# A change to a kernel

A Trainium2 kernel in raw Bass. Each change is traced through the code before it is run; then its result is given, and at the end why.

## The inputs

From the reference program:

~~~python
kernel_name = 'mk_cond_seq_d1_seqx_r2_4bd396'
~~~

The reference program's inputs, by name, type and shape:

~~~text
x: float32 [8, 1024, 512]
cond_1024: float32 [8, 512]
L0_cond_Wqkv: float32 [512, 1536]
L0_cond_Wproj: float32 [512, 512]
L0_cond_bproj: float32 [512]
L0_cond_W1: float32 [512, 2048]
L0_cond_b1: float32 [2048]
L0_cond_W2: float32 [2048, 512]
L0_cond_b2: float32 [512]
L0_cond_g1: float32 [512]
L0_cond_be1: float32 [512]
L0_cond_g2: float32 [512]
L0_cond_be2: float32 [512]
L0_cond_Wada: float32 [512, 3072]
L0_cond_bada: float32 [3072]
~~~

## The kernel

This version passes the check below. Parts that the changes do not touch are left out, as marked.

~~~python
from contextlib import ExitStack
import concourse.bass as bass
from concourse import mybir
ALU = mybir.AluOpType
ACT = mybir.ActivationFunctionType
AX_X = mybir.AxisListType.X
F32 = mybir.dt.float32
F32R = mybir.dt.float32r
BF16 = mybir.dt.bfloat16
P = 128
EPS = 1e-5
MASKED = -1e30
LOWEST = -3e38
GH = 4
HALF = 512
NCH = 12
IT_STEPS = 24
BODY_STEPS = 48
ERING = 8
XB = 512
NXR = XB // P
AHEAD = 3
A_TURNS = 4
A_NV, A_NQK = 4, 8
# ... lines 25 to 43 stand in the diff
OUT_LAG = 3
ATT_AT, ATT_SPLIT_AT, BASE_AT = 0, 1, 4
PROJECT_AT = (5, 6)
RESIDUAL_AT = (6, 7)
STATS_AT, RSTD_AT, NORM_AT, TURN2_AT, REST_AT = 8, 9, 10, 11, 11
ROWS_HI_AT, ROWS_LO_AT = 12, 13
FINISH_AT = OUT_LAG - 1
PIECE_BODY = 13
PIECE_AT = {8: 0, 18: 1, 28: 2, 38: 3}
# ... lines 53 to 60 left out
def max_chunks():
    out = []
    for qt in range(8):
        for part in range(1 + qt // 4):
            k0 = HALF * part
            out.append((qt, part, k0, min(HALF, P * (qt + 1) - k0)))
    return out
CHUNKS = score_chunks()
MAXES = max_chunks()
# ... lines 70 to 80 stand in the diff
    eng.wait_ge(sem, value)
def build(nc, x, cond, Wqkv, Wproj, bproj, W1, b1, W2, b2, g1, be1, g2, be2, Wada, bada, out):
    B, T, D = x.shape
    H, HD = 16, 32
    F = W1.shape[1]
    KT = D // P
    FT = F // P
    ROWS = B * T
    QK3 = 3 * D
    SCALE = float(HD) ** -0.5
    VW = HD + 1
    IPB = H // GH
    NIT = B * IPB
    NU = NIT // 2
    NPAIR = 2 * NIT
    NXB = ROWS // XB
    NA = ROWS // RA
    NR = RA // P
    KTN = T // P
    assert NIT == NA == 32 and NXB == NU == 16 and KT == 4 and NR == 2 and T == 1024 and IPB == 4
    x_rows = x.rearrange("b t d -> (b t) d")
    out_rows = out.rearrange("b t d -> (b t) d")
    qk_dram = nc.dram_tensor("qk_split", (2, IPB, 2, P, ROWS), F32, kind="Internal").ap()
    v_dram = nc.dram_tensor("values", (ROWS, H, VW), F32, kind="Internal").ap()
# ... lines 105 to 107 left out
    with ExitStack() as keep:
        sems = {}
        def sem(name):
            if name not in sems:
                sems[name] = keep.enter_context(nc.semaphore(name))
            return sems[name]
# ... lines 114 to 125 left out
        power = sb(keep, "power", [P, NXR])
# ... lines 127 to 129 left out
        xin = sb(att, "xin", [P, NXR, D])
        xn = sb(att, "xn", [P, NXR, D])
        xm_h = sb(att, "xm_h", [P, KT, XB], F32R)
        xm, xm_l = sb_full_low(att, "xm", [P, KT, XB])
# ... lines 134 to 136 left out
        stats = sb(att, "stats", [P, NXR, 6])
        aggr = sb(att, "aggr", [P, NXR, 2])
        rstd = sb(att, "rstd", [P, NXR])
        veps = sb(att, "veps", [P, NXR])
        qk_hl = sb(att, "qk_hl", [P, QK_RING, 2, XB])
        vaug = sb(att, "vaug", [P, V_RING, H, VW])
# ... lines 143 to 145 left out
        qst = sb(att, "qst", [P, 4, T], F32R)
# ... lines 147 to 157 left out
        m_row = sb(att, "m_row", [GH * KTN, P], F32R)
# ... lines 159 to 194 left out
        m_loaded = [sem(f"m_loaded{s}") for s in range(2)]
        max_loaded = [sem(f"max_loaded{s}") for s in range(2)]
        v_loaded = [sem(f"v_loaded{s}") for s in range(2)]
        qk_stored = [sem(f"qk_stored{s}") for s in range(QK_RING)]
        v_stored = [sem(f"v_stored{s}") for s in range(V_RING)]
        o_stored = [sem(f"o_stored{s}") for s in range(2)]
        A_NLO = A_NQK
# ... lines 202 to 209 left out
        def past(eng, name):
            eng.sem_inc(sem(f"past_{name}"), 1)
        def group(u, ahead):
            i = u * 2 + ahead
            return i // IPB, i % IPB
        def step_of(s):
            return divmod(s, NCH)
        block = keep.enter_context(nc.Block())
        @block.sync
        def _(sp):
            sp.dma_start(csb[:, 0], cond).then_inc(sem("cond_loaded"), 16)
            sp.dma_start(bada_sb[:], bada.rearrange("(n d) -> n d", n=6).partition_broadcast(B))\
              .then_inc(sem("bada_loaded"), 16)
# ... lines 223 to 234 stand in the diff
                    for k in range(KT):
                        sp.dma_start(wqkv[:, k], wq_v[:, k]).then_inc(sem(f"wqkv_loaded{k}"), 16)
            def store_modulation(first, end):
                sp.wait_ge(sem("mod_ready"), end)
                past(sp, "sp")
# ... lines 240 to 256 stand in the diff
                past(sp, "sp")
                i = u * 2 + pair // 2 if pair >= 0 else u * 2 - 1
                b, hg = i // IPB, i % IPB
                cols = bass.ds(b * T + half * HALF, HALF)
                for hd in range(2):
                    h = hg * GH + 2 * (pair % 2) + hd
                    dst = o_dram[h, :, cols] if isinstance(u, int) else \
# ... lines 264 to 275 stand in the diff
                wait(sp, sem("scores_ready"), u * (8 * NCH) + (pair - 1) * (2 * NCH))
                past(sp, "sp")
                for hd in range(2):
                    j = 2 * (pair % 2) + hd
                    for tile, kind in ((kst, 1), (qst, 0)):
                        src = qk_dram[kind, hg] if isinstance(u, int) else \
                            qk_dram[kind, bass.ds(hg, 1)].rearrange("a s p r -> (a s) p r")
                        src = src[:, HD * j:HD * (j + 1), bass.ds(b * T, T)]
                        twice = ((0, 2, src), (2, 1, src[0])) if kind == 1 else ((1, 2, src), (0, 1, src[0]))
                        for first, n, what in twice:
                            sp.dma_start(tile[HD * first:HD * (first + n), j, :].bitcast(F32), what)\
                              .then_inc(qk_loaded[pair % 2], 16)
            def load_max(u, ahead):
                b, hg = group(u, ahead)
                for s in range(QK_RING):
                    sp.wait_ge(qk_stored[s], (b + 1) * (2 * A_NQK // QK_RING * 16))
                    past(sp, "sp")
                wait(sp, sem("max_formed"), u * (2 * NCH) + (ahead - 1) * NCH)
                past(sp, "sp")
                for tile, kind in ((kmx, 1), (qmx, 0)):
                    src = qk_dram[kind, hg, 0] if isinstance(u, int) else \
                        qk_dram[kind, bass.ds(hg, 1), 0].rearrange("a p r -> (a p) r")
                    sp.dma_start(tile[:, ahead % 2, :].bitcast(F32), src[:, bass.ds(b * T, T)])\
                      .then_inc(max_loaded[ahead % 2], 16)
            def load_v(u, ahead):
                b, hg = group(u, ahead)
                for s in range(V_RING):
                    sp.wait_ge(v_stored[s], (b + 1) * (2 * A_NV // V_RING * 16))
                    past(sp, "sp")
                wait(sp, sem("pv_done"), u * (4 * NCH) + (ahead - 1) * (2 * NCH))
                past(sp, "sp")
# ... lines 307 to 328 stand in the diff
                if isinstance(u, int) and u == NU - 1:
                    src = wp_v[:, 2 * q:2 * q + 2]
                    dst = wa[:, n].rearrange("p (k d) -> p k d", k=2)
                else:
                    src = w1_v[:, bass.ds((u - PIECE_BODY) * 2 + q // 2, 1), q % 2].rearrange("p k f -> p (k f)")
                    dst = wa[:, bass.ds(n, 1)].rearrange("p a f -> p (a f)")
                sp.dma_start(dst, src).then_inc(sem(f"w1p_loaded{q}"), 16)
            def body(u, with_a, with_ln, pieces):
                last = isinstance(u, int) and u == NU - 1
                for s in range(BODY_STEPS):
                    pair, c = step_of(s)
# ... lines 340 to 349 stand in the diff
                        load_v(u, h + 1)
                    if c in O_STORE_AT:
# ... lines 352 to 361 stand in the diff
            with sp.Fori(1, NU - AHEAD - 1) as u:
                body(u, True, True, 0)
            body(NU - AHEAD - 1, True, False, 0)
            with sp.Fori(NU - AHEAD, NU - 1) as u:
                body(u, False, False, 4)
            body(NU - 1, False, False, 2)
            o_store(NU - 1, 3, 1)
            for s in range(2):
# ... lines 370 to 374 left out
            def load_attended(u, parts=(0, 1)):
                rows = bass.ds(u * RA, RA)
                wait(sp, sem("att_ready"), u)
                o_v = o_dram.rearrange("(k j) c r -> j c k r", j=GH)
                r_v = r_dram.rearrange("(k j) r -> j k r", j=GH)
                for j in range(GH):
                    for part in parts:
                        src = o_v[j, 0:HD, :, rows] if part == 0 else \
                            r_v[j, :, rows].partition_broadcast(HD)
                        sp.dma_start(oin[HD * j:HD * (j + 1), part], src).then_inc(sem("o_loaded"), 16)
            def load_gate(dst, m, u, done):
                b = u // IPB
                src = mod_dram[m, b] if isinstance(u, int) else \
                    mod_dram[m, bass.ds(b, 1)].rearrange("a d -> (a d)")
                sp.dma_start(dst, src.partition_broadcast(P)).then_inc(done, 16)
            def load_x_gate(u):
                wait(sp, sem("x1_based"), u)
# ... lines 392 to 394 left out
                wait(sp, sem("turned2"), 2 * u)
                sp.dma_start(xc[:], x_rows[bass.ds(u * RA, RA)].rearrange("(r p) d -> p r d", p=P))\
                  .then_inc(sem("xc_loaded"), 16)
            def load_gate2(u, par):
                wait(sp, sem("y_added"), 2 * (u - 1) if not isinstance(u, int) or u > 0 else 0)
                load_gate(gate2[:, par], 5, u, sem("gate2_loaded"))
            def store_rows(u, par):
                sp.wait_ge(sem("y_added"), 2 * u + 2)
                sp.dma_start(out_rows[bass.ds(u * RA, RA)].rearrange("(r p) d -> p r d", p=P), x1[:, par])\
# ... lines 404 to 424 left out
            with sp.Fori(1, NA // 2 - 1) as uu:
# ... lines 426 to 433 left out
        def _(pe):
# ... lines 435 to 440 left out
            def modulation(first, end):
                for n in range(first, end + 1):
                    if n < end:
                        pe.wait_ge(sem(f"wada_loaded{n}"), 16)
                        wait(pe, sem("mod_ready"), n - 1)
# ... lines 446 to 456 left out
            def a_turn(ia, k, alone):
                bank = k % 2 if alone else 1
                if k == 0:
                    pe.wait_ge(sem("xn_ready"), ia + 1)
                wait(pe, sem("a_copied"), ia * A_N + k - int(alone))
                for r in range(NXR):
                    mm = pe.transpose(psA[:, bank, r * P:(r + 1) * P], xn[:, r, k * P:(k + 1) * P], ident[:])
                mm.then_inc(sem("a_formed"), 1)
            def a_item(ia, n, part, parts, alone):
                bank = n % 2 if alone else 1
                if part == 0:
                    if n == 0:
                        pe.wait_ge(sem("xm_hi"), ia + 1)
                        pe.wait_ge(sem("xm_lo_pool"), ia + 1)
                        pe.wait_ge(sem("xm_lo"), ia + 1)
                    wait(pe, sem("a_copied"), ia * A_N + A_TURNS + n - int(alone))
                for q in range(A_MM * part // parts, A_MM * (part + 1) // parts):
                    k = q // 3
                    ends = dict(start=(q == 0), stop=(q == A_MM - 1), skip_group_check=True)
                    if n < A_NV:
                        a, w = ((xm_h, wqkv_h), (xm_h, wqkv_l), (xm_l, wqkv_h))[q % 3]
                        mm = pe.matmul(psA[:, bank, :], a[:, k, n * P:(n + 1) * P], w[:, k, 2 * D:3 * D], **ends)
                    else:
                        m = n - A_NV
                        a, w = ((xm_h, wqkv_h), (xm_l, wqkv_h), (xm_h, wqkv_l))[q % 3]
                        mm = pe.matmul(psA[:, bank, :], w[:, k, m * P:(m + 1) * P], a[:, k, :], **ends)
                if part == parts - 1:
                    mm.then_inc(sem("a_formed"), 1)
            def max_item(u, ahead, n):
                i = u * 2 + ahead
                if n == 0:
                    pe.wait_ge(max_loaded[ahead % 2], (u + ahead // 2 + 1) * 32)
                    wait(pe, sem("m_turned"), i)
                wait(pe, sem("max_reduced"), i * NCH + n)
                qt, part, k0, w = MAXES[n]
                diag = k0 + w == P * (qt + 1)
                for h in range(GH):
                    rows = slice(HD * h, HD * (h + 1))
                    mm = pe.matmul(psS[:, h, 0:w], qmx[rows, ahead % 2, qt * P:(qt + 1) * P],
                                   kmx[rows, ahead % 2, k0:k0 + w], start=True, stop=True)
                if diag:
                    for h in range(GH):
                        mm = pe.matmul(psS[:, h, w - P:w], ident_b[:], mask_q[:], start=False, stop=True,
                                       skip_group_check=True)
                mm.then_inc(sem("max_formed"), 1)
            def max_turn(u, ahead):
                pe.wait_ge(sem("max_joined"), u * 2 + ahead + 1)
                pe.transpose(psS[0:GH * KTN, 0, 0:P], mxc[:].rearrange("p h t -> p (h t)"), ident[:])\
                  .then_inc(sem("max_turned"), 1)
            def scores(u, s, hd):
                pair, c = step_of(s)
                if c == 0 and hd == 0:
                    pe.wait_ge(qk_loaded[pair % 2], (u * 2 + pair // 2 + 1) * 128)
                    pe.wait_ge(m_loaded[pair % 2], (u * 2 + pair // 2 + 1) * 16)
                wait(pe, sem("exp_done"), (u * BODY_STEPS + s) * 2 + hd - 1)
                _, kt, q0, w = CHUNKS[c]
                j = 2 * (pair % 2) + hd
                pe.matmul(psT[:, hd, 0:w], kst[0:97, j, kt * P:(kt + 1) * P], qst[0:97, j, q0:q0 + w],
                          start=True, stop=True).then_inc(sem("scores_ready"), 1)
            def values(u, s):
                if s < 0:
                    u, s = u - 1, s + BODY_STEPS
                pair, c = step_of(s)
                g = u * 4 + pair
                if c == 0 and pair % 2 == 0:
                    pe.wait_ge(v_loaded[pair // 2], (u + 1) * 16)
                if c in (0, 4):
                    wait(pe, sem("o_copied"), g * 2 + c // 4)
                if c in DIAG:
                    pe.wait_ge(sem("masked"), g * len(DIAG) + DIAG.index(c) + 2)
                else:
                    pe.wait_ge(sem("exp_done"), (u * BODY_STEPS + s) * 2 + 4)
                past(pe, "pe")
                for d in range(2):
                    half, kt, q0, w = CHUNKS[c + d]
                    for hd in range(2):
                        j = 2 * (pair % 2) + hd
                        cols = slice(q0 - HALF * half, q0 - HALF * half + w)
                        mm = pe.matmul(psO[64 * hd:64 * hd + VW, cols], vst[:, pair // 2, kt, VW * j:VW * (j + 1)],
# ... lines 536 to 560 stand in the diff
                    a_turn(ia, k, True)
                for n in range(A_ITEMS):
                    a_item(ia, n, 0, 1, True)
                    if ia == AHEAD - 1:
                        if n == 0:
                            pe.wait_ge(sem("coef_ready"), 2)
                            pe.wait_ge(sem("masks_ready"), 1)
                        max_item(0, 0, n)
                if ia == 0:
                    modulation(2, 6)
# ... lines 571 to 583 stand in the diff
                wait(pe, sem("y2_done"), 2 * (u - 1) + r + 1 if not isinstance(u, int) or u > 0 else 0)
                n = 0
                for k in range(KT):
                    for a, w in ((a_h, wp_h), (a_h, wp_l), (a_l, wp_h)):
                        mm = pe.matmul(psP[:, r, :], a[:, par, k, r * P:(r + 1) * P], w[:, k, :],
                                       start=(n == 0), stop=(n == 3 * KT - 1))
                        n += 1
                mm.then_inc(sem("projected"), 1)
# ... lines 592 to 599 left out
            def hidden(u, par, m):
                if m == 0:
                    pe.wait_ge(sem("rows_lo"), u + 1)
                wait(pe, sem("gelu_done"), u * FT + m - 3)
# ... lines 604 to 610 left out
            def mlp_out(u, m):
                if isinstance(u, int) and u == 0 and m % 2 == 0:
                    pe.wait_ge(sem("w2_lo"), m // 2 + 1)
                pe.wait_ge(sem("h_lo"), u * FT + m + 1)
                for r in range(NR):
                    if m == 0:
                        wait(pe, sem("gated2"), 2 * u - 1 + r if not isinstance(u, int) or u > 0 else 0)
                    for n, (a, w) in enumerate(((h_h, w2_h), (h_h, w2_l), (h_l, w2_h))):
# ... lines 619 to 622 left out
            def rows(u, par, prepare):
                for m in range(FT):
                    hidden(u, par, m)
                    if prepare:
                        if m in PROJECT_AT:
                            project(u + 1, 1 - par, PROJECT_AT.index(m))
# ... lines 629 to 632 left out
                    elif not (isinstance(u, int) and u == 0):
# ... lines 634 to 640 left out
            with pe.Fori(1, NA // 2 - 1) as uu:
# ... lines 642 to 648 left out
        def _(act):
# ... lines 650 to 654 left out
            def a_modulate(ia, k, alone):
                b = ia // 2
                act.wait_ge(sem("a_formed"), ia * A_N + k + 1)
                ca, cb = (coef[:, w, b, k:k + 1] if isinstance(ia, int) else
                          coef[:, w, bass.ds(b, 1), k] for w in (0, 1))
                act.activation(xm[:, k, :], psA[:, k % 2 if alone else 1, :], ACT.Identity, scale=ca, bias=cb)\
                   .then_inc(sem("a_copied"), 1)
            def a_copy(ia, n, alone):
                if n < A_NV:
                    wait(act, v_stored[n % V_RING], (ia * (A_NV // V_RING) + n // V_RING) * 16)
                    dst = vaug[:, n % V_RING, :, 0:HD]
                    src = psA[:, n % 2 if alone else 1, :].rearrange("p (h c) -> p h c", c=HD)
                else:
                    m = n - A_NV
                    wait(act, qk_stored[m % QK_RING], (ia * (A_NQK // QK_RING) + m // QK_RING) * 16)
                    dst, src = qk_hl[:, m % QK_RING, 1], psA[:, n % 2 if alone else 1, :]
                act.wait_ge(sem("a_formed"), ia * A_N + A_TURNS + n + 1)
                act.activation(dst, src, ACT.Copy).then_inc(sem("a_copied"), 1)
            def exps(u, s):
                c = s % NCH
                w = CHUNKS[c][3]
                wait(act, sem("pv_done"), u * BODY_STEPS + s - ERING + 1)
                for hd in range(2):
                    act.wait_ge(sem("scores_ready"), (u * BODY_STEPS + s) * 2 + hd + 1)
                    act.activation(e[:, s % ERING, hd, 0:w], psT[:, hd, 0:w], ACT.Exp, scale=SCALE)\
                       .then_inc(sem("exp_done"), 1)
            def o_copy(u, pair, half):
                g = u * 4 + pair
                wait(act, o_stored[half], g * 32)
                act.wait_ge(sem("pv_done"), g * NCH + (4 if half == 0 else NCH))
                act.activation(o_sb[0:64 + VW, half, :], psO[0:64 + VW, :], ACT.Copy).then_inc(sem("o_copied"), 1)
            def piece_high(u, q):
                n = (u - PIECE_BODY) * 4 + q
# ... lines 688 to 703 stand in the diff
                        piece_high(u, PIECE_AT[s])
            for k in range(KT):
                act.wait_ge(sem(f"wqkv_loaded{k}"), 16)
                act.activation(wqkv_h[:, k, :], wqkv[:, k, :], ACT.Copy).then_inc(sem("wqkv_hi"), 1)
            act.wait_ge(sem("coef_ready"), 1)
            act.wait_ge(sem("ones_set"), V_RING)
            for ia in range(AHEAD):
                for k in range(A_TURNS):
# ... lines 712 to 723 stand in the diff
            for n in range(W2_PIECES):
                if n == 0:
                    act.wait_ge(sem("sums_loaded"), 16)
                if n == 2:
                    act.wait_ge(sem("o_loaded"), 8 * 16)
                act.dma_start(w2_piece(w2_full, n), w2_piece(w2_v, n)).then_inc(sem(f"w2_loaded{n}"), 16)
            def modulate2(u, par):
                b = u // IPB
                for n in range(2):
                    act.wait_ge(sem("turned2"), 2 * u + n + 1)
                    for k in range(2):
                        kk = 2 * n + k
                        ca, cb = (coef[:, w, b, kk:kk + 1] if isinstance(u, int) else
                                  coef[:, w, bass.ds(b, 1), kk] for w in (2, 3))
# ... lines 738 to 740 left out
            def gelu(u, m):
                wait(act, sem("mlp_done"), u * FT + m - 3)
# ... lines 743 to 754 left out
            with act.Fori(1, NA // 2 - 1) as uu:
# ... lines 756 to 760 left out
        def _(dve):
# ... lines 762 to 784 left out
                        dve.tensor_scalar(coef[:, 2 * c + w, :, k], turned[:, scale, k, :], 1.0,
                                          gb[:, 2 * c + w, k:k + 1], ALU.add, ALU.mult).then_inc(sem("coef_step"), 1)
                dve.wait_ge(sem("coef_step"), 2 * KT * (c + 1))
                dve.tensor_tensor(coef[:, 2 * c + 1].rearrange("p b k -> p k b"),
                                  coef[:, 2 * c + 1].rearrange("p b k -> p k b"), turned[:, shift], ALU.add)\
                   .then_inc(sem("coef_ready"), 1)
            modulation(0, 2)
            dve.wait_ge(sem("small_loaded"), 5 * 16)
            coefficients(0, 0, 1)
# ... lines 794 to 800 stand in the diff
                    dve.wait_ge(sem("ln_stats"), ia * NXR + r + 1)
                    past(dve, "dve")
                    dve.bn_aggr(aggr[:, r], stats[:, r]).then_inc(sem("ln_aggr"), 1)
                dve.wait_ge(sem("ln_aggr"), ia * NXR + NXR)
                dve.tensor_scalar_add(veps[:], aggr[:, :, 1], EPS).then_inc(sem("ln_veps"), 1)
            def normalise(ia, r):
                dve.wait_ge(sem("ln_rstd"), ia + 1)
                wait(dve, sem("a_formed"), ia * A_N - A_ITEMS)
                a = dve.tensor_scalar(xn[:, r], xin[:, r], aggr[:, r, 0:1], rstd[:, r:r + 1],
                                      ALU.subtract, ALU.mult)
                if r == NXR - 1:
                    a.then_inc(sem("xn_ready"), 1)
            def layer_norm(ia):
                for r in range(NXR):
                    ln_stats(ia, r)
                ln_aggregate(ia)
                for r in range(NXR):
                    normalise(ia, r)
            def a_split(ia):
                dve.wait_ge(sem("a_copied"), ia * A_N + A_TURNS)
                wait(dve, sem("a_formed"), ia * A_N)
                dve.tensor_copy(xm_h[:], xm[:]).then_inc(sem("xm_hi"), 1)
            def a_split_low(ia):
                k = slice(KT // 2, KT)
                dve.wait_ge(sem("xm_hi"), ia + 1)
                dve.tensor_tensor(xm_l[:, k], xm[:, k], xm_h[:, k].bitcast(F32), ALU.subtract)\
                   .then_inc(sem("xm_lo"), 1)
            def a_high(ia, n):
                if n >= A_NV:
                    m = n - A_NV
                    dve.wait_ge(sem("a_copied"), ia * A_N + A_TURNS + n + 1)
                    dve.tensor_copy(qk_hl[:, m % QK_RING, 0].bitcast(F32R), qk_hl[:, m % QK_RING, 1])\
                       .then_inc(sem("qk_hi"), 1)
            def max_item(u, ahead, n):
                i = u * 2 + ahead
                qt, part, _, w = MAXES[n]
                if n == 0:
                    wait(dve, sem("max_joined"), i)
                dve.wait_ge(sem("max_formed"), i * NCH + n + 1)
                dve.tensor_reduce(mx[:, part, :, qt], psS[:, :, 0:w], AX_X, ALU.max).then_inc(sem("max_reduced"), 1)
            def max_join(u, ahead):
# ... lines 842 to 847 stand in the diff
                dve.tensor_copy(m_row[:], psS[0:GH * KTN, 0, 0:P]).then_inc(sem("m_turned"), 1)
            def body(u, with_a, with_ln):
# ... lines 850 to 865 stand in the diff
                        ln_stats(u + AHEAD + 1, LN_STATS_AT.index(s))
                    if with_ln and s == LN_AGGR_AT:
                        ln_aggregate(u + AHEAD + 1)
                    if with_ln and s in LN_NORM_AT:
                        normalise(u + AHEAD + 1, LN_NORM_AT.index(s))
            layer_norm(0)
            for ia in range(AHEAD):
                a_split(ia)
                a_split_low(ia)
                for n in range(A_ITEMS):
                    if n == 3:
                        layer_norm(ia + 1)
                    a_high(ia, n)
                    if ia == AHEAD - 1:
                        if n == 0:
                            dve.wait_ge(sem("mx_set"), 1)
                        max_item(0, 0, n)
                if ia == 0:
# ... lines 884 to 891 stand in the diff
            body(NU - AHEAD - 1, True, False)
            with dve.Fori(NU - AHEAD, NU - 1) as u:
                body(u, False, False)
            body(NU - 1, False, False)
            dve.wait_ge(sem("sums_loaded"), 16)
            dve.reciprocal(x1[:, 1], x1[:, 0]).then_inc(sem("sums_inverted"), 1)
            def attended(u, par):
                dve.wait_ge(sem("o_loaded"), 8 * 16 * (u + 1))
                wait(dve, sem("hidden_ready"), (u - 1) * FT if not isinstance(u, int) or u > 1 else 0)
# ... lines 901 to 915 left out
            def residual(u, par, r):
                dve.wait_ge(sem("projected"), u * NR + r + 1)
                wait(dve, sem("y_added"), 2 * (u - 1) + r - 1)
                dve.tensor_tensor(tmp[:, r], psP[:, r], gate1[:], ALU.mult).then_inc(sem("gated"), 1)
                dve.wait_ge(sem("gated"), u * NR + r + 1)
                if r == 0:
                    dve.wait_ge(sem("xc_based"), u + 1)
                    wait(dve, sem(f"out_stored{par}"), (u // 2) * 16 if isinstance(u, int) else u * 8 - 8 * par)
# ... lines 924 to 928 left out
            def deviation(u):
                for r in range(NR):
                    dve.wait_ge(sem("ln2_stats"), u * NR + r + 1)
                    past(dve, "dve")
# ... lines 933 to 958 left out
            def finish(u, par):
                dve.wait_ge(sem("mlp_done"), (u + 1) * FT)
                for r in range(NR):
                    wait(dve, sem("x1_step"), u * NR + r + 1)
# ... lines 963 to 968 left out
            def prepare_step(u, par, m):
# ... lines 970 to 975 left out
                if m in RESIDUAL_AT:
                    residual(u, par, RESIDUAL_AT.index(m))
# ... lines 978 to 989 left out
            def rows(u, par, prepare):
                for m in range(FT):
                    hidden_high(u, m)
                    if m == FINISH_AT and not (isinstance(u, int) and u == 0):
# ... lines 994 to 1000 left out
            with dve.Fori(1, NA // 2 - 1) as uu:
# ... lines 1002 to 1007 left out
        def _(pool):
# ... lines 1009 to 1017 left out
            for r in range(V_RING):
                pool.memset(vaug[:, r, :, HD:VW], 1.0).then_inc(sem("ones_set"), 1)
# ... lines 1020 to 1026 left out
            def a_split(ia):
                pool.wait_ge(sem("xm_hi"), ia + 1)
                low(xm_l[:, 0:KT // 2], xm[:, 0:KT // 2], xm_h[:, 0:KT // 2]).then_inc(sem("xm_lo_pool"), 1)
            def a_low(ia, n):
                if n >= A_NV:
                    m = n - A_NV
                    pool.wait_ge(sem("qk_hi"), ia * A_NQK + m + 1)
                    pool.tensor_tensor(qk_hl[:, m % QK_RING, 1].bitcast(F32R), qk_hl[:, m % QK_RING, 1],
                                       qk_hl[:, m % QK_RING, 0], ALU.subtract).then_inc(sem("a_lo_done"), 1)
            def mask(u, s):
                if s % NCH in DIAG:
                    pool.wait_ge(sem("exp_done"), (u * BODY_STEPS + s) * 2 + 2)
                    past(pool, "pool")
                    at = e[:, s % ERING, :, 0:P]
                    pool.affine_select(out=at, in_=at, compare_op=ALU.is_ge, fill=0.0, base=0,
                                       pattern=[[0, 2], [1, P]], channel_multiplier=-1).then_inc(sem("masked"), 1)
            def piece_low(u, q, part):
                n = (u - PIECE_BODY) * 4 + q
                cols = slice(part * 512, (part + 1) * 512)
                pool.wait_ge(sem("w1p_hi"), n + 1)
                low(wa_l[:, bass.ds(n, 1), cols], wa[:, bass.ds(n, 1), cols], wa_h[:, bass.ds(n, 1), cols])\
                    .then_inc(sem("w1p_lo"), 1)
# ... lines 1049 to 1056 stand in the diff
                        a_rstd(u + AHEAD + 1)
                    for part in range(2):
                        q = PIECE_AT.get(s - PIECE_LOW_LAG - 2 * part)
                        if q is not None and q < pieces:
                            piece_low(u, q, part)
            a_rstd(0)
            for ia in range(AHEAD):
                a_split(ia)
                for n in range(A_ITEMS):
# ... lines 1066 to 1071 stand in the diff
            body(NU - AHEAD - 1, True, False, 0)
            with pool.Fori(NU - AHEAD, NU - 1) as u:
                body(u, False, False, 4)
            body(NU - 1, False, False, 2)
            def w2_split(n):
                pool.wait_ge(sem(f"w2_loaded{n}"), 16)
                pool.tensor_scalar(w2_piece(w2_h, n), w2_piece(w2_full, n), 1.0, 1.0, ALU.mult, ALU.mult)\
                    .then_inc(sem("w2_hi"), 1)
                pool.wait_ge(sem("w2_hi"), n + 1)
# ... lines 1081 to 1098 left out
            with pool.Fori(1, NA - 1) as u:
# ... lines 1100 to 1106 left out
def kernel(**inputs):
# ... lines 1108 to 1119 left out
    for i, (shape, dtype) in enumerate(_OUTS):
# ... lines 1121 to 1126 left out
~~~

## The check

Each version is built for the chip and then run in the instruction-level simulator with its race detector on. The run must end, and the outputs must be finite and agree with the reference within bounds. A version can fail by a data race, a semaphore race, a deadlock, NaN or inf, wrong values, a read of memory that it has not written, or a refusal by the build. The simulator fills memory that was never written with NaN and refuses most reads of bytes that still belong to an earlier tile.

## Change 1, to the kernel above

~~~diff
--- before.py
+++ after.py
@@ -25,19 +25,19 @@
 A_ITEMS = A_NV + A_NQK
 A_N = A_TURNS + A_ITEMS
 A_MM = 12
-A_FIRST, A_STEPS = 8, 3
+A_LENGTHS = (3, 3, 4) * 4
 A_STORE_LAG = 2
 QK_RING = 4
-V_RING = 2
-TURN_AT = (0, 1, 2, 3)
-SPLIT_HI_AT, SPLIT_LO_AT = 5, 6
-LOAD_X_AT = 4
-LN_STATS_AT, LN_AGGR_AT, LN_NORM_AT = (26, 27, 28, 29), 31, (38, 39, 40, 41)
+V_RING = 4
+TURN_AT = (40, 41, 42, 43)
+SPLIT_HI_AT, SPLIT_LO_AT = 44, 45
+LOAD_X_AT = (5, 7, 9, 11)
+LN_STATS_AT, LN_AGGR_AT, LN_NORM_AT = (20, 22, 24, 26), 28, (32, 34, 36, 38)
 MAX_AT = {r: (1, (r + 5) // 2) for r in range(1, 18, 2)} | {r: (2, (r - 19) // 2) for r in (19, 21, 23)}
 MAX_EARLY = 3
-JOIN_AT = 18
-PLACE_AT = 20
-LOAD_MAX_AT, LOAD_V_AT = 2, 4
+JOIN_AT, MAX_TURN_AT = 18, 19
+PLACE_AT = {20: 0, 21: 1}
+LOAD_MAX_AT, LOAD_V_AT = 8, 16
 O_COPY_AT = {6: (0, 0), 2: (1, 1)}
 O_STORE_AT = {7: (0, 0), 3: (1, 1)}
 RA = 256
@@ -70,11 +70,14 @@
 DIAG = [c for c, (_, kt, q0, _) in enumerate(CHUNKS) if q0 == P * kt]
 assert len(CHUNKS) == len(MAXES) == NCH
 def item_at(s):
-    n, part = divmod(s - A_FIRST, A_STEPS)
-    return (n, part) if 0 <= n < A_ITEMS else None
+    for n, length in enumerate(A_LENGTHS):
+        if s < length:
+            return n, s, length
+        s -= length
+    return None
 def item_ended(s):
-    n, part = divmod(s - A_FIRST, A_STEPS)
-    return n if part == A_STEPS - 1 and 0 <= n < A_ITEMS else None
+    at = item_at(s) if s >= 0 else None
+    return at[0] if at and at[1] == at[2] - 1 else None
 def wait(eng, sem, value):
     if isinstance(value, int) and value <= 0:
         return
@@ -223,12 +226,13 @@
             for n, v in enumerate((g1, be1, g2, be2)):
                 sp.dma_start(gb[:, n], v).then_inc(sem("small_loaded"), 16)
             sp.dma_start(b1c[:], b1).then_inc(sem("small_loaded"), 16)
-            def load_x(ia):
-                wait(sp, sem("xn_ready"), ia)
-                past(sp, "sp")
-                sp.dma_start(xin[:], x_rows[bass.ds(ia * XB, XB)].rearrange("(r p) d -> p r d", p=P))\
-                  .then_inc(sem("x_loaded"), 16)
-            load_x(0)
+            def load_x(ia, r):
+                if r == 0:
+                    wait(sp, sem("xn_ready"), ia)
+                    past(sp, "sp")
+                sp.dma_start(xin[:, r], x_rows[bass.ds(ia * XB + r * P, P)]).then_inc(sem(f"x_loaded{r}"), 16)
+            for r in range(NXR):
+                load_x(0, r)
             for n in range(6):
                 sp.dma_start(wada[:, n], wa_v[:, :, n * D:(n + 1) * D]).then_inc(sem(f"wada_loaded{n}"), 16)
                 if n == 1:
@@ -240,17 +244,11 @@
                 sp.dma_start(mod_dram[first:end].rearrange("n b d -> b n d"), mod[:, first:end])\
                   .then_inc(sem("mod_stored"), 16)
             def a_store(ia, n):
-                if n < A_NV:
-                    sp.wait_ge(sem("a_copied"), ia * A_N + A_TURNS + n + 1)
-                    past(sp, "sp")
-                    sp.dma_start(v_dram[bass.ds(ia * XB + n * P, P)].rearrange("p h c -> p (h c)"),
-                                 vaug[:, n % V_RING].rearrange("p h c -> p (h c)")).then_inc(v_stored[n % V_RING], 16)
-                else:
-                    m = n - A_NV
-                    sp.wait_ge(sem("a_lo_done"), ia * A_NLO + m + 1)
-                    past(sp, "sp")
-                    sp.dma_start(qk_dram[m // IPB, m % IPB, :, :, bass.ds(ia * XB, XB)].rearrange("a p r -> p a r"),
-                                 qk_hl[:, m % QK_RING]).then_inc(qk_stored[m % QK_RING], 16)
+                m = n - A_NV
+                sp.wait_ge(sem("a_lo_done"), ia * A_NLO + m + 1)
+                past(sp, "sp")
+                sp.dma_start(qk_dram[m // IPB, m % IPB, :, :, bass.ds(ia * XB, XB)].rearrange("a p r -> p a r"),
+                             qk_hl[:, m % QK_RING]).then_inc(qk_stored[m % QK_RING], 16)
             def o_store(u, pair, half):
                 g = u * 4 + pair
                 sp.wait_ge(sem("o_copied"), g * 2 + half + 1)
@@ -264,12 +262,14 @@
                         o_dram[bass.ds(h, 1), :, cols].rearrange("a c r -> (a c) r")
                     sp.dma_start(dst, o_sb[64 * hd:64 * hd + VW, half, :]).then_inc(o_stored[half], 16)
             store_modulation(0, 2)
-            load_x(1)
-            for n in range(A_ITEMS):
+            for r in range(NXR):
+                load_x(1, r)
+            for n in range(A_NV, A_ITEMS):
                 a_store(0, n)
             store_modulation(2, 6)
-            load_x(2)
-            for n in range(A_ITEMS):
+            for r in range(NXR):
+                load_x(2, r)
+            for n in range(A_NV, A_ITEMS):
                 a_store(1, n)
             def load_qk(u, pair):
                 b, hg = group(u, pair // 2)
@@ -307,22 +307,16 @@
                 src = v_dram[bass.ds(b * T, T)].rearrange("(k p) h c -> p k (h c)", p=P)
                 sp.dma_start(vst[:, ahead % 2], src[:, :, bass.ds(hg * (GH * VW), GH * VW)])\
                   .then_inc(v_loaded[ahead % 2], 16)
-            def place_max(u, pair):
-                sp.wait_ge(sem("m_turned"), u * 2 + pair // 2 + 1)
-                past(sp, "sp")
-                s = pair % 2
-                sp.dma_start(qst[96:97, 2 * s:2 * s + 2, :].rearrange("a j t -> a (j t)").bitcast(F32),
-                             m_row[16 * s:16 * s + 16, :].bitcast(F32)).then_inc(m_loaded[s], 16)
             sp.wait_ge(sem("mod_stored"), 32)
             sp.wait_ge(sem("mod_turned"), 6)
             load_max(0, 0)
             load_qk(0, 0)
             load_max(0, 1)
             load_v(0, 0)
-            load_x(AHEAD)
-            for n in range(A_ITEMS):
+            for r in range(NXR):
+                load_x(AHEAD, r)
+            for n in range(A_NV, A_ITEMS):
                 a_store(AHEAD - 1, n)
-            place_max(0, 0)
             def load_piece(u, q):
                 n = (u - PIECE_BODY) * 4 + q
                 sp.wait_ge(sem("a_formed"), NXB * A_N)
@@ -340,10 +334,6 @@
                     h, r = divmod(s, IT_STEPS)
                     if c == 0 and not (last and pair == 3):
                         load_qk(u, pair + 1)
-                        if pair % 2 == 0:
-                            place_max(u, pair + 1)
-                    if r == PLACE_AT and not (last and h == 1):
-                        place_max(u, 2 * h + 2)
                     if r == LOAD_MAX_AT and not last:
                         load_max(u, h + 2)
                     if r == LOAD_V_AT and not (last and h == 1):
@@ -352,10 +342,10 @@
                         back, half = O_STORE_AT[c]
                         if not (isinstance(u, int) and u == 0 and pair < back):
                             o_store(u, pair - back, half)
-                    if with_a and item_ended(s - A_STORE_LAG) is not None:
+                    if with_a and (item_ended(s - A_STORE_LAG) or 0) >= A_NV:
                         a_store(u + AHEAD, item_ended(s - A_STORE_LAG))
-                    if with_ln and s == LOAD_X_AT:
-                        load_x(u + AHEAD + 1)
+                    if with_ln and s in LOAD_X_AT:
+                        load_x(u + AHEAD + 1, LOAD_X_AT.index(s))
                     if s in (1, 2, 3, 4) and s - 1 < pieces:
                         load_piece(u, s - 1)
             body(0, True, True, 0)
@@ -536,25 +526,30 @@
                                        e[:, (s + d) % ERING, hd, 0:w], start=(kt == 0), stop=True,
                                        skip_group_check=True)
                     mm.then_inc(sem("pv_done"), 1)
-            def body(u, with_a):
+            def body(u, with_a, with_ln):
                 last = isinstance(u, int) and u == NU - 1
                 for s in range(BODY_STEPS):
                     h, r = divmod(s, IT_STEPS)
                     for hd in range(2):
                         scores(u, s, hd)
-                    if with_a and s in TURN_AT:
-                        a_turn(u + AHEAD, TURN_AT.index(s), False)
-                    if with_a and item_at(s):
-                        n, part = item_at(s)
-                        a_item(u + AHEAD, n, part, A_STEPS, False)
-                    if r in MAX_AT:
-                        d, n = MAX_AT[r]
-                        if not (last and h + d >= 2):
-                            max_item(u, h + d, n)
-                    if r == JOIN_AT and not (last and h == 1):
+                    if with_ln and s in TURN_AT:
+                        a_turn(u + AHEAD + 1, TURN_AT.index(s), False)
+                    at = item_at(s) if with_a else None
+                    late = s % 2 == 1 and at is not None and at[1] == 0
+                    if at and not late:
+                        a_item(u + AHEAD, *at, False)
+                    if r == MAX_TURN_AT and not (last and h == 1):
                         max_turn(u, h + 1)
+                    d, n = MAX_AT.get(r, (2, 0))
+                    with_max = r in MAX_AT and not (last and h + d >= 2)
+                    if with_max and r != MAX_TURN_AT:
+                        max_item(u, h + d, n)
                     if s % 2 == 1 and not (isinstance(u, int) and u == 0 and s == 1):
                         values(u, s - 3)
+                    if with_max and r == MAX_TURN_AT:
+                        max_item(u, h + d, n)
+                    if late:
+                        a_item(u + AHEAD, *at, False)
             pe.wait_ge(sem("wqkv_lo"), KT)
             for ia in range(AHEAD):
                 for k in range(A_TURNS):
@@ -571,13 +566,16 @@
             max_turn(0, 0)
             for n in range(MAX_EARLY):
                 max_item(0, 1, n)
+            for k in range(A_TURNS):
+                a_turn(AHEAD, k, False)
             pe.wait_ge(sem("kst_set"), 1)
-            body(0, True)
-            with pe.Fori(1, NU - AHEAD) as u:
-                body(u, True)
+            body(0, True, True)
+            with pe.Fori(1, NU - AHEAD - 1) as u:
+                body(u, True, True)
+            body(NU - AHEAD - 1, True, False)
             with pe.Fori(NU - AHEAD, NU - 1) as u:
-                body(u, False)
-            body(NU - 1, False)
+                body(u, False, False)
+            body(NU - 1, False, False)
             values(NU - 1, BODY_STEPS - 2)
             def project(u, par, r):
                 pe.wait_ge(sem("att_lo"), u + 1)
@@ -688,16 +686,33 @@
                 act.wait_ge(sem(f"w1p_loaded{q}"), (u - PIECE_BODY + 1) * 16)
                 act.activation(wa_h[:, bass.ds(n, 1)], wa[:, bass.ds(n, 1)], ACT.Copy)\
                    .then_inc(sem("w1p_hi"), 1)
-            def body(u, with_a, pieces):
+            def v_store(ia, n):
+                act.wait_ge(sem("a_copied"), ia * A_N + A_TURNS + n + 1)
+                past(act, "act")
+                act.dma_start(v_dram[bass.ds(ia * XB + n * P, P)].rearrange("p h c -> p (h c)"),
+                              vaug[:, n].rearrange("p h c -> p (h c)")).then_inc(v_stored[n], 16)
+            def place_max(u, ahead, s):
+                wait(act, sem("scores_ready"), (u * 2 + ahead - 1) * (4 * NCH) + (s + 1) * (2 * NCH))
+                act.wait_ge(sem("m_turned"), u * 2 + ahead + 1)
+                past(act, "act")
+                act.dma_start(qst[96:97, 2 * s:2 * s + 2, :].rearrange("a j t -> a (j t)").bitcast(F32),
+                              m_row[16 * s:16 * s + 16, :].bitcast(F32)).then_inc(m_loaded[s], 16)
+            def body(u, with_a, with_ln, pieces):
+                last = isinstance(u, int) and u == NU - 1
                 for s in range(BODY_STEPS):
                     pair, c = step_of(s)
+                    h, r = divmod(s, IT_STEPS)
                     exps(u, s)
                     if c in O_COPY_AT:
                         back, half = O_COPY_AT[c]
                         if not (isinstance(u, int) and u == 0 and pair < back):
                             o_copy(u, pair - back, half)
-                    if with_a and s in TURN_AT:
-                        a_modulate(u + AHEAD, TURN_AT.index(s), False)
+                    if with_a and item_ended(s - 1) is not None and item_ended(s - 1) < A_NV:
+                        v_store(u + AHEAD, item_ended(s - 1))
+                    if r in PLACE_AT and not (last and h == 1):
+                        place_max(u, h + 1, PLACE_AT[r])
+                    if with_ln and s in TURN_AT:
+                        a_modulate(u + AHEAD + 1, TURN_AT.index(s), False)
                     if with_a and item_ended(s) is not None:
                         a_copy(u + AHEAD, item_ended(s), False)
                     if s in PIECE_AT and PIECE_AT[s] < pieces:
@@ -712,12 +727,19 @@
                     a_modulate(ia, k, True)
                 for n in range(A_ITEMS):
                     a_copy(ia, n, True)
-            body(0, True, 0)
-            with act.Fori(1, NU - AHEAD) as u:
-                body(u, True, 0)
+                    if 0 < n <= A_NV:
+                        v_store(ia, n - 1)
+            for s in range(2):
+                place_max(0, 0, s)
+            for k in range(A_TURNS):
+                a_modulate(AHEAD, k, False)
+            body(0, True, True, 0)
+            with act.Fori(1, NU - AHEAD - 1) as u:
+                body(u, True, True, 0)
+            body(NU - AHEAD - 1, True, False, 0)
             with act.Fori(NU - AHEAD, NU - 1) as u:
-                body(u, False, 4)
-            body(NU - 1, False, 2)
+                body(u, False, False, 4)
+            body(NU - 1, False, False, 2)
             o_copy(NU - 1, 3, 1)
             for half in range(2):
                 act.wait_ge(o_stored[half], 32 * NPAIR)
@@ -794,7 +816,7 @@
             for k in range(KT):
                 wqkv_low(k)
             def ln_stats(ia, r):
-                dve.wait_ge(sem("x_loaded"), 16 * (ia + 1))
+                dve.wait_ge(sem(f"x_loaded{r}"), 16 * (ia + 1))
                 dve.bn_stats(stats[:, r], xin[:, r]).then_inc(sem("ln_stats"), 1)
             def ln_aggregate(ia):
                 for r in range(NXR):
@@ -842,6 +864,8 @@
                 i = u * 2 + ahead
                 dve.wait_ge(sem("max_reduced"), i * NCH + NCH)
                 dve.tensor_tensor(mxc[:], mx[:, 0], mx[:, 1], ALU.max).then_inc(sem("max_joined"), 1)
+            def max_row(u, ahead):
+                i = u * 2 + ahead
                 for s in range(2):
                     wait(dve, m_loaded[s], i * 16)
                 dve.wait_ge(sem("max_turned"), i + 1)
@@ -850,16 +874,18 @@
                 last = isinstance(u, int) and u == NU - 1
                 for s in range(BODY_STEPS):
                     h, r = divmod(s, IT_STEPS)
+                    if r == JOIN_AT and not (last and h == 1):
+                        max_join(u, h + 1)
+                    if r == MAX_TURN_AT and not (last and h == 1):
+                        max_row(u, h + 1)
                     if r in MAX_AT:
                         d, n = MAX_AT[r]
                         if not (last and h + d >= 2):
                             max_item(u, h + d, n)
-                    if r == JOIN_AT and not (last and h == 1):
-                        max_join(u, h + 1)
-                    if with_a and s == SPLIT_HI_AT:
-                        a_split(u + AHEAD)
-                    if with_a and s == SPLIT_LO_AT:
-                        a_split_low(u + AHEAD)
+                    if with_ln and s == SPLIT_HI_AT:
+                        a_split(u + AHEAD + 1)
+                    if with_ln and s == SPLIT_LO_AT:
+                        a_split_low(u + AHEAD + 1)
                     if with_a and item_ended(s - 1) is not None:
                         a_high(u + AHEAD, item_ended(s - 1))
                     if with_ln and s in LN_STATS_AT:
@@ -884,8 +910,11 @@
                     modulation(2, 6)
                     coefficients(1, 3, 4)
             max_join(0, 0)
+            max_row(0, 0)
             for n in range(MAX_EARLY):
                 max_item(0, 1, n)
+            a_split(AHEAD)
+            a_split_low(AHEAD)
             body(0, True, True)
             with dve.Fori(1, NU - AHEAD - 1) as u:
                 body(u, True, True)
@@ -1049,8 +1078,8 @@
             def body(u, with_a, with_ln, pieces):
                 for s in range(BODY_STEPS):
                     mask(u, s)
-                    if with_a and s == SPLIT_LO_AT:
-                        a_split(u + AHEAD)
+                    if with_ln and s == SPLIT_LO_AT:
+                        a_split(u + AHEAD + 1)
                     if with_a and item_ended(s - 1) is not None:
                         a_low(u + AHEAD, item_ended(s - 1))
                     if with_ln and s == LN_AGGR_AT:
@@ -1066,6 +1095,7 @@
                     if n == 3:
                         a_rstd(ia + 1)
                     a_low(ia, n)
+            a_split(AHEAD)
             body(0, True, True, 0)
             with pool.Fori(1, NU - AHEAD - 1) as u:
                 body(u, True, True, 0)
~~~

### Trace

1. Hunks in order.
- Constants: `A_LENGTHS` replaces the 3-step items, `V_RING` goes from 2 to 4, the turn, split and layer-norm positions move, and `PLACE_AT = {20: 0, 21: 1}`.
- `item_at` and `item_ended` now return triples from the length table.
- SP: `load_x` is split per r onto `x_loaded{r}`. `a_store` handles only q/k. `place_max` leaves SP.
- PE: turns run one item ahead (`u + AHEAD + 1`), `max_turn` moves to r = 19, some items are issued after `values`, and turns for item 3 join the prologue.
- ACT: gains `v_store` (`vaug`, `v_stored`) and `place_max` (`qst` row 96, `m_row`, `m_loaded`). Modulation runs one item ahead.
- DVE: waits on `x_loaded{r}`, `max_row` is split from `max_join`, and the splits run one item ahead.
- Pool: the split runs one item ahead.

2. Item table. The lengths sum to 40. Starts are 0,3,6,10,13,16,20,23,26,30,33,36 and ends are 2,5,9,12,15,19,22,25,29,32,35,39. Turns at 40..43 therefore come after item 11 on PE, and a_copy(11) at s = 39 precedes a_modulate at s = 40 on ACT. The counts of `a_formed` and `a_copied` keep the order "4 turns, 12 items" per ia. Trips: body 0 does items of ia 3 and turns of ia 4. Body 11 (last with_ln) turns ia 15, and body 12 does its items. NXB = 16 agrees.

3. Can the earlier turns overwrite `xm` or `xm_h` in use? `a_modulate(4, 0)` waits for `a_formed` 65. That turn follows on PE the items of ia 3, which waited for `xm_hi`, `xm_lo_pool` and `xm_lo` at 4, so all readers of `xm` are done. `a_split(4)` waits `a_formed` 64, meaning every item of ia 3 is complete, before writing `xm_h`. Both low halves wait for `xm_hi`. Ordered.

4. `xin` and `xn`. `load_x(ia, 0)` waits `xn_ready >= ia`, and r = 1..3 follow it on the SP queue, so issue comes after the wait. Each r has its own semaphore with one DMA in flight. `normalise(4)` waits `a_formed >= 64 - 12 = 52`, exactly the turns of ia 3, which the prologue supplies. These hold.

5. `vaug`. With four slots, `a_copy` waits `v_stored[n] >= ia * 16`, and `v_store` waits `a_copied >= ia*16 + 4 + n + 1` before issuing. `load_v` wants (b+1)*(2*4//4*16) = (b+1)*32, and two items per b each give 16. In the prologue `0 < n <= A_NV` stores slots 0..3. The ones columns are awaited by `ones_set >= V_RING` with four memsets. Consistent.

6. psS and `m_row`. At r = 18 DVE joins. At r = 19 PE's `max_turn` waits `max_joined`, then `max_row` copies out, and `max_item(.., h+2, 0)` waits `m_turned >= u*2+h+2`, which that copy supplies. DVE runs max_row before max_item at r = 19, so there is no cycle there. `max_row(0, 1)` wants `m_loaded[s] >= 16`, supplied by the ACT prologue.

7. `place_max` in the ACT prologue: for s = 0 the wait value is -48 + 24 = -24, for s = 1 it is -48 + 48 = 0, and both are skipped. `m_turned >= 1` comes from DVE `max_row(0, 0)`, which needs PE `max_turn(0, 0)`, issued before PE's turns of ia 3. The prologue proceeds.

8. `place_max` in body 0, h = 0. At r = 20: `place_max(0, 1, 0)` waits `scores_ready >= (0 + 1 - 1)*48 + 24 = 24`. Twelve steps of two scores give 24 after step 11, so it is met. At r = 21: `place_max(0, 1, 1)` waits `scores_ready >= 0 + 2*24 = 48`. Is 48 reachable while ACT stands at step 21? Each step adds 2, so 48 needs the scores of steps 22 and 23.

9. Follow PE. `scores` waits `exp_done >= (u*48 + s)*2 + hd - 1`. ACT has run `exps(0, 21)` before place_max in that step, so `exp_done` is at most 44.
- Step 22, hd 0: needs 43, met, `scores_ready` = 45.
- Step 22, hd 1: needs 44, met, `scores_ready` = 46.
- Step 23, hd 0: needs 45. The 45th exp is the first of `exps(0, 22)`, which sits behind the blocked wait on ACT.

So `scores_ready` stops at 46 and ACT wants 48. The cycle is ACT's wait in place_max, then PE's first score of step 23, then exps of step 22, then ACT. Only `scores` increments `scores_ready` and only `exps` increments `exp_done` in the printed code.

10. Could the condition spare it? `if r in PLACE_AT and not (last and h == 1)` is true for u = 0, h = 0, r = 21. ACT is strictly FIFO and its sequencer holds at `wait_ge`, so exps of step 22 cannot pass. The wait itself is a genuine guard: pair 1 of the iteration still reads `qst[.., 2:4]` row 96 until step 23. Its position is too early by at least one step. The former SP placement sat at the next pair's c = 0, off the ACT queue.

11. Is anything met earlier? The PE values at steps up to 21 need `pv_done`, `masked` and `exp_done` in their old relation. `a_item` parts use `A_MM * part // parts` with 3 or 4 parts and cover all 12 products. Late items (starts 3, 13, 23, 33) wait for the copy of an item ended at s - 1, which ACT has queued without depending on this step's `values`. The left-out lines hide memory totals; `vaug` adds two slots of 16*33*4 = 2112 bytes, 4224 bytes per partition, and the total cannot be formed.

12. Weighing: the stall in body 0, step 21, is certain on every schedule, since it rests on counts alone. No race was found before it. The forecast is a hang, with ACT waiting for 48 scores while PE can give 46.

Verdict before the run: it deadlocks (chance of passing: 2 in 100).

### Result

The version deadlocked.

~~~text
DeadlockException: Deadlock detected!
simulate(): machine quiescent with 32 timeline(s) still parked — deadlock:
  core 0 I-12710: parked on SemWait { wait: SyncWait { sync_type: semaphore, id: 141, ant_name: Some("max_formed"), wait_mode: sem_ge_imm, wait_value: Some(27), wait_reg: None }, receive_overhead_ns: 7 }
  core 0 I-14054: parked on SemWait { wait: SyncWait { sync_type: semaphore, id: 180, ant_name: Some("exp_done"), wait_mode: sem_ge_imm, wait_value: Some(46), wait_reg: None }, receive_overhead_ns: 8 }
  core 0 I-279: parked on SemWait { wait: SyncWait { sync_type: semaphore, id: 142, ant_name: Some("scores_ready"), wait_mode: sem_ge_imm, wait_value: Some(48), wait_reg: None }, receive_overhead_ns: 0 }
  core 0 I-2976: parked on SemWait { wait: SyncWait { sync_type: semaphore, id: 180, ant_name: Some("exp_done"), wait_mode: sem_ge_imm, wait_value: Some(45), wait_reg: None }, receive_overhead_ns: 29 }
[cut]
~~~

## Trying a fix

Steps 8 and 9 found it. I-279, parked on `scores_ready` 48, is SP's `load_qk(0, 3)`, which waits for the same count as ACT's `place_max(0, 1, 1)` at r = 21; I-2976, on `exp_done` 45, is the first score of step 23. `max_formed` 27 and `exp_done` 46 fit DVE and Pool waiting behind them. The message is cut.

~~~diff
--- before.py
+++ after.py
@@ -37,5 +37,5 @@
 MAX_EARLY = 3
 JOIN_AT, MAX_TURN_AT = 18, 19
-PLACE_AT = {20: 0, 21: 1}
+PLACE_AT = {20: 0, 23: 1}
 LOAD_MAX_AT, LOAD_V_AT = 8, 16
 O_COPY_AT = {6: (0, 0), 2: (1, 1)}
~~~

At r = 23 `exps` has already waited for the iteration's 48th score, so the guard on `qst` is kept and never blocks ACT. The row is needed only at the next iteration's c = 12 step, and `max_row` only at its r = 19, so both stay supplied. In the loops the counts shift alike by 96 each trip. A later score increment follows the counted ones on PE. The risk is a second fault hidden after body 0, step 21, or in the left-out lines. Chance of passing: 87 in 100.

The patched version passed the check.

The patch cures the fault: slot 1's `scores_ready` guard stays, and the last `exps` of the iteration has already awaited its count. The run confirms the patched version, which was not run on a chip. It gives up two steps of lead for that copy. The forecast's "c = 12 step" is false: `c` ends at 11, and PE awaits the row at `c == 0` of the pair starting at r = 12. Reading Pool's wait rested on left-out lines behind `DIAG`.

## Why change 1 failed

A wait may stand only where its counts can be reached with that engine's queue stopped at it; `scores` and `exps` feed each other, so the printed counts decide. Before the change, SP issued the placement after `load_qk`, whose `scores_ready` wait guarded it, and `exps` did not stand behind that wait in the same queue. A chip would hang too: the Trainium skill's page on PSUM calls the ScalarE queue strict FIFO, and the cycle rests on semaphore counts.

The trace in hindsight. The forecast was right, by the real cause; steps 8 and 9 decided it. Step 1 is wrong in one detail: `item_at` returns a triple, but `item_ended` returns only the item number `at[0]` or `None`; steps 2 to 12 do not rest on it. Step 11 is wrong to say that the PE values need `pv_done`: `values` raises it, and waits for `masked` or `exp_done`, and at some steps for `v_loaded` and `o_copied`; the forecast does not rest on that. Recounted and agreeing: item starts and ends, -24 and 0 in step 7, 65 and 64 in step 3, 52 in step 4, and the 4224 bytes in step 11. Step 10's "too early by at least one step" also holds: after `exps(0, 22)`, `exp_done` 46 would release both scores of step 23. The patched version goes one step further, to r = 23. The space total in step 11 rested on left-out lines; the program was built and simulated, so space did not stop it. The trace named no second fault, and the patched version showed none under the check.

To carry over. When a wait, here the guard of a DMA issue, moves onto an engine whose own instructions feed the awaited semaphore through another engine, count how far that engine can get with the queue stopped at the wait; here two scores per step and a wait of `exp_done` one behind gave 46 against 48.
